# A change to a kernel

A Trainium2 kernel in raw Bass. Each change is traced through the code before it is run; then its result is given, and at the end why.

## The inputs

From the reference program:

~~~python
kernel_name = 'mk_gnn_ffn_d1_gnn_r32_29fac0'
~~~

The reference program's inputs, by name, type and shape:

~~~text
x: float32 [3125, 256]
src: int32 [50000]
dst: int32 [50000]
edge_weight: float32 [50000]
L0_gnn_W: float32 [256, 256]
L0_gnn_b: float32 [256]
L0_ffn_sW1: float32 [256, 256]
L0_ffn_sb1: float32 [256]
L0_ffn_sW2: float32 [256, 128]
L0_ffn_sb2: float32 [128]
L0_ffn_sW3: float32 [128, 256]
L0_ffn_sb3: float32 [256]
L0_ffn_eW1: float32 [4, 256, 128]
L0_ffn_eb1: float32 [4, 128]
L0_ffn_eW2: float32 [4, 128, 64]
L0_ffn_eb2: float32 [4, 64]
L0_ffn_eW3: float32 [4, 64, 256]
L0_ffn_eb3: float32 [4, 256]
L0_ffn_gW: float32 [256, 4]
L0_ffn_gb: float32 [4]
~~~

## The kernel

This version passes the check below. Parts that the changes do not touch are left out, as marked.

~~~python
from collections import namedtuple
from contextlib import ExitStack
import concourse.bass as bass
from concourse import mybir
P = 128
F32 = mybir.dt.float32
I32 = mybir.dt.int32
ALU = mybir.AluOpType
ACT = mybir.ActivationFunctionType
AX_X = mybir.AxisListType.X
LN_EPS = 1e-5
N_NODES, N_EDGES, D = 3125, 50000, 256
KD = D // P
N_TILES = -(-N_NODES // P)
TAIL = N_NODES - (N_TILES - 1) * P
PAIR = 2 * P
N_CHUNKS = -(-N_EDGES // P)
TAIL_EDGES = N_EDGES - (N_CHUNKS - 1) * P
STEP = 8
COLS = 392
# ... lines 21 to 23 left out
MARGIN = 28
G_TILES = 18
G_NODES = G_TILES * P
G_CHUNKS = -(-(G_NODES + MARGIN) // STEP)
SLOT = 32
TRIPLE = 3
BATCH = 12
QUADS = 3
N_BATCHES = -(-G_CHUNKS // BATCH)
# ... lines 33 to 39 stand in the diff
WIN = 5
HI = N_TILES
GROUP = 4
BLOCK = 16
STEPS_A, STEPS_B, LOOK = 7, 8, 12
THRESH = STEPS_A * STEPS_B
PADDED = 408
# ... lines 47 to 50 left out
DENSE = [Unit("D", 0, 18, 2, PAIR), Unit("D", 1, 20, 2, PAIR), Unit("D", 2, 22, 1, P),
         Unit("D", 3, 23, 2, P + TAIL)]
WINDOWS = [-(-u.tok // WIN) for u in DENSE]
LOADED = [-(-n // GROUP) * GROUP for n in WINDOWS]
REC0 = [sum(LOADED[:v]) for v in range(len(DENSE))]
N_WINDOWS = sum(LOADED)
assert N_EDGES == N_NODES * P // STEP and max(WINDOWS) < THRESH
def chunk_at(b, pos):
    order = [TRIPLE * g + i for i in range(TRIPLE) for g in range(4)]
    order = [j for j in order if b * BATCH + j < G_CHUNKS]
    return order[pos]
def batch_size(b):
    return min(BATCH, G_CHUNKS - b * BATCH)
def quad(b, i):
    return [(pos, chunk_at(b, pos)) for pos in range(batch_size(b)) if chunk_at(b, pos) % TRIPLE == i]
def batches_of(u):
    lo, hi = u.tile * P, u.tile * P + u.tok
    step = STEP * BATCH
    return [b for b in range(N_BATCHES) if step * b - BELOW < hi and step * b - BELOW + REACH > lo]
def users_of(b):
    return [u for u in GATHERED if b in batches_of(u)]
GROUPS = [(v, g) for v in range(len(DENSE)) for g in range(-(-WINDOWS[v] // GROUP))]
BLOCKS = [(v, t0, min(BLOCK, LOADED[v] - t0)) for v in range(len(DENSE))
          for t0 in range(0, LOADED[v], BLOCK)]
def block_of(v, g):
    return [(w, t0 // BLOCK) for w, t0, _ in BLOCKS].index((v, g * GROUP // BLOCK))
# ... lines 77 to 89 stand in the diff
        pieces += [("mult", v, h) for h in range(HI)]
    names = ("lin", "turn", "l1a", "l1b", "l1c", "l2", "tgt", "spr", "l3")
    waiting = {"G": list(GATHERED), "D": list(DENSE)}
# ... lines 93 to 95 left out
    def after(item, plus=0.0):
        return done[item] + plus if item in done else 1e9
    def quad_ready(b, i):
        t = gather[b, i]
        if i == 0 and b > 0:
            t = max(t, after(("quad", b - 1, QUADS - 1), 0.9))
        if i == 0 and b >= KEEP:
            t = max([t] + [after(("merge", u)) for u in users_of(b - KEEP)])
        return t
    def data_ready(u):
        if u.kind == "G":
            return after(("quad", batches_of(u)[-1], QUADS - 1), 0.9)
        return after(("mult", u.i, HI - 1), 0.9)
    def start_ready(u):
        t = data_ready(u)
        return max(t, after(("lin", units[-1]), 0.8)) if units else t
    def step_ready(name, u):
        q = units.index(u)
        before = units[q - 1] if q else None
        def free(step, plus):
            return after((step, before), plus) if before else 0.0
        return {"lin": lambda: max(after(("merge", u), 0.9) if u.kind == "G" else 0.0, free("lin", 0.8)),
                "turn": lambda: max(after(("lin", u), 3.6), free("tgt", 0.6)),
                "l1a": lambda: max(after(("turn", u), 0.8), free("l2", 1.3)),
                "l1b": lambda: 0.0,
                "l1c": lambda: after(("l1a", u), 1.0),
                "l2": lambda: after(("l1c", u), 1.0),
                "tgt": lambda: after(("l1a", u), 5.0),
                "spr": lambda: max(after(("tgt", u), 0.6), free("l3", 0.8)),
                "l3": lambda: max(after(("spr", u), 1.0), after(("l2", u), 1.9))}[name]()
    def piece_ready(item):
# ... lines 127 to 133 stand in the diff
        if h:
            return 0.0
        t = after(("build", max(k for k, (w, g) in enumerate(GROUPS) if w == v)), 1.0)
        return max(t, after(("lin", DENSE[v - 1]))) if v else t
# ... lines 138 to 149 stand in the diff
            ready.append((quad_ready(*quads[0]), 0, ("quad",) + quads[0]))
        for rank, (u, left) in enumerate(open_units):
            ready.append((step_ready(left[0], u), 2 + rank, (left[0], u)))
        if len(open_units) < 2:
            for u in [waiting[kind][0] for kind in "DG" if waiting[kind]]:
                ready.append((start_ready(u), 1, ("merge" if u.kind == "G" else "lin", u)))
        if pieces:
            ready.append((piece_ready(pieces[0]), 9, pieces[0]))
        now = max(now, min(r[0] for r in ready))
        _, _, item = min((r for r in ready if r[0] <= now), key=lambda r: (r[1], r[0]))
        name, of = item[0], item[1]
        if name == "quad":
            quads.pop(0)
        elif name in ("build", "mult"):
            pieces.pop(0)
        elif of not in units:
            units.append(of)
            waiting[of.kind].pop(0)
            open_units.append((of, list(names if name == "merge" else names[1:])))
# ... lines 169 to 172 left out
        begin, now = now, now + cost(item)
        done[item] = now
# ... lines 175 to 214 left out
        elif name == "l2":
            put("act", now + 0.1, "h2", of)
        elif name == "tgt":
            put("dve", now + 0.1, "turned", of)
        elif name == "spr":
            put("dve", max(now + 0.1, done[("l2", of)] + 1.0), "weigh", of)
        elif name == "l3":
            put("dve", now + 0.1, "finish", of)
    return {e: [item for _, _, item in sorted(o, key=lambda r: r[:2])] for e, o in orders.items()}, units
# ... lines 224 to 226 left out
def build(nc, x, src, src_tail, dst, dst_tail, nxt, nxt_tail, wgt, wgt_tail, rec, gnn_wt, gnn_b, sw1,
          ew1, b1, sw2, ew2, b2, sw3, ew3, b3, gate_w, gate_b, out, force_general=False):
    table = nc.dram_tensor("normalised_rows", [N_NODES, D], F32)
    assert UNITS[0].tok == PAIR and len(UNITS) == len(GATHERED) + len(DENSE)
    with ExitStack() as ctx:
        def sb(name, shape, dt=F32):
            return ctx.enter_context(nc.sbuf_tensor(name, shape, dt))
        def bank(name):
            return ctx.enter_context(nc.psum_tensor(name, [P, 512], F32))
        def sem(name):
            return ctx.enter_context(nc.semaphore(name))
        x_sb = sb("x_sb", [P, N_TILES, D])
        xn_all = sb("xn_all", [P, N_TILES, D])
        stats0 = sb("stats0", [P, N_TILES, 6])
        mv0 = sb("mv0", [P, N_TILES, 2])
# ... lines 242 to 254 stand in the diff
        dst_f = sb("dst_f", [P, PADDED])
        w_all = sb("w_all", [P, COLS])
        starts = sb("starts", [P, COLS])
        rel = sb("rel", [P, BASES, TRIPLE])
        posn = sb("posn", [P, N_BATCHES])
        faults = sb("faults", [P, 8])
        fault = sb("fault", [P, 1])
        worst = sb("worst", [1, 1])
        flag = sb("flag", [1, 1], I32)
        steps5 = sb("steps5", [P, THRESH])
        thresholds = sb("thresholds", [P, THRESH])
        smaller_n = sb("smaller_n", [P, len(DENSE), THRESH])
        begin_f = sb("begin_f", [P, len(DENSE), THRESH])
        begin_d = sb("begin_d", [P, THRESH])
        begin_i = sb("begin_i", [P, len(DENSE), THRESH], I32)
        rows = sb("rows", [P, ROW_SLOTS, D])
        select = sb("select", [P, RING, BATCH, SLOT])
        windows = sb("windows", [P, KEEP, D])
        place = sb("place", [P, KEEP, REACH])
        records = sb("records", [P, N_WINDOWS + GROUP, 3], I32)
        hi_i = sb("hi_i", [P, N_WINDOWS], I32)
        lo_i = sb("lo_i", [P, N_WINDOWS], I32)
# ... lines 277 to 279 left out
        low_1h = sb("low_1h", [P, RING, GROUP, P])
        high_1h = sb("high_1h", [P, RING, GROUP, HI])
        node_1h = sb("node_1h", [P, RING, GROUP, WIN])
        high_node = sb("high_node", [P, RING, GROUP, HI, WIN])
        dense = sb("dense", [P, HI, max(WINDOWS) * WIN])
# ... lines 285 to 290 stand in the diff
        top_row = sb("top_row", [P, P])
        ones = sb("ones", [P, P])
        before = sb("before", [P, E, E])
# ... lines 294 to 337 left out
        agg_all = xn_all[:, :, :].rearrange("p t d -> p (t d)").rearrange("p (k n) -> p k n", k=KD)
        gen_select = select[:, :, :, :].rearrange("p r j n -> p (r j n)")[:, 0:GEN * P].rearrange(
            "p (j n) -> p j n", j=GEN)
        src_now = sb("src_now", [P, GEN], I32)
# ... lines 342 to 350 left out
        def by_half(t):
            return t[:, :].rearrange("p (k n) -> p k n", k=2)
        LG = 0
# ... lines 354 to 362 stand in the diff
        s_filled = sem("s_filled")
        s_const = sem("s_const")
        s_stats0 = sem("s_stats0")
        s_var0 = sem("s_var0")
        s_std0 = sem("s_std0")
# ... lines 368 to 381 stand in the diff
        s_rel = sem("s_rel")
        s_posn = sem("s_posn")
        s_smaller = sem("s_smaller")
        s_smaller_n = sem("s_smaller_n")
        s_counted = sem("s_counted")
# ... lines 387 to 392 stand in the diff
        s_flag = sem("s_flag")
        s_table = sem("s_table")
        s_rows = [sem(f"s_rows{j}") for j in range(RING * QUADS)]
        s_used = [sem(f"s_used{j}") for j in range(RING * QUADS)]
# ... lines 397 to 401 left out
        s_records = [sem(f"s_records{i}") for i in range(len(BLOCKS))]
# ... lines 403 to 414 left out
        steps_of_unit = (
            "lin x1 stats var std rstd xn turned xt logits logit top low ex total inv gate gtop "
            "ahead tied tied_before glow gex order rank kept ktotal kinv mix mix_turned mixt "
            "h1a h1b h1 l2 h2 spread mixed end y").split()
# ... lines 419 to 421 left out
        s_gen_rows = [sem(f"s_gen_rows{j}") for j in range(GEN)]
        s_gen_idx = sem("s_gen_idx")
        s_gen_rel = sem("s_gen_rel")
# ... lines 425 to 432 stand in the diff
            return [min(unit.tok - t * P, P) for t in range(unit.T)]
        def stores_of(unit):
            return 1 if unit.tok % P == 0 else 2
# ... lines 436 to 438 left out
            return sum(unit.kind == "G" for unit in UNITS[:n])
        def rows_wait(b, i):
# ... lines 441 to 447 stand in the diff
                                 x[t0 * P:(t0 + n) * P, :].rearrange("(t p) d -> p t d", p=P)
                                 ).then_inc(s_x[g], 16)
# ... lines 450 to 461 stand in the diff
                v, t0, n = BLOCKS[i]
                if t0 == 0:
                    sp.wait_ge(s_begin_i, v + 1)
                with sp.Fori(0, n, GROUP) as t:
                    _, begins = nc.values_load_multi_w_load_instructions(
                        begin_i[0:1, v, bass.ds(t + t0, GROUP)], engines=[sp.engine], min_val=0,
                        max_val=N_EDGES - P)
                    for k, at in enumerate(begins):
                        sp.dma_start(records[:, bass.ds(t + (REC0[v] + t0 + k), 1), :].rearrange(
                            "p t c -> p (t c)"), rec[bass.ds(at, P), :]).then_inc(s_records[i], 16)
# ... lines 472 to 485 left out
            def store(n):
                unit = UNITS[n]
                sp.wait_ge(s["y"], n + 1)
                whole, at = unit.tok // P, unit.tile * P
                sp.dma_start(out[at:at + whole * P, :].rearrange("(t p) d -> p t d", p=P),
                             u.y[:, 0:whole, :]).then_inc(s_out, 16)
# ... lines 492 to 503 stand in the diff
                store(n)
            sp.wait_ge(s_out, 16 * stores_before(len(UNITS)))
            for i in range(len(BLOCKS)):
                sp.wait_ge(s_records[i], 16 * BLOCKS[i][2])
        @block.gpsimd
        def _(pool):
            pool.iota(starts[:, :], pattern=[[STEP, COLS]], base=-MARGIN, channel_multiplier=0,
# ... lines 511 to 523 left out
                               channel_multiplier=-64).then_inc(s_const, 1)
            pool.wait_ge(s_const, 6)
# ... lines 526 to 546 stand in the diff
                    for j in range(GEN):
                        pool.indirect_dma_start(
                            rows[:, j, :], None, table[:, :],
# ... lines 550 to 559 stand in the diff
                                rows[:, b % RING * BATCH + pos, :], None, table[:, :],
                                bass.IndirectOffsetOnAxis(ap=src_all[:, c:c + 1], axis=0)
                            ).then_inc(s_rows[slot], 16)
        @block.scalar
        def _(act):
# ... lines 565 to 592 stand in the diff
                act.activation(std0[0:r, t0:t0 + n], mv0[0:r, t0:t0 + n, 1], ACT.Sqrt,
                               bias=eps[0:r, :]).then_inc(s_std0, 1)
# ... lines 595 to 607 stand in the diff
                if b >= KEEP:
                    act.wait_ge(s_merged, 1 + max(unit.i for unit in users_of(b - KEEP)))
# ... lines 610 to 622 left out
            def copy_sums(n):
# ... lines 624 to 630 left out
                if n >= 2:
                    act.wait_ge(s["lin"], n - 1)
                act.activation(sums[n % 2][:, :, 0:unit.tok], by_half(from_ps)[:, :, 0:unit.tok],
                               ACT.Copy).then_inc(s_copied[unit.kind], 1)
            def deviation(q):
                T, n = UNITS[q].T, q + 1
                act.wait_ge(s["var"], n)
                act.activation(u.std[q % 2][:, 0:T], u.mv[q % 2][:, 0:T, 1], ACT.Sqrt,
                               bias=eps[:, :]).then_inc(s["std"], 1)
# ... lines 640 to 654 left out
            def relu1(q, k):
                tok, n = UNITS[q].tok, q + 1
                if k == 0 and q:
                    act.wait_ge(s["l2"], q)
# ... lines 659 to 664 left out
            def relu2(q):
                tok, n = UNITS[q].tok, q + 1
                act.wait_ge(s["l2"], n)
                if q:
                    act.wait_ge(s["end"], q)
                act.activation(u.h2[:, 0, 0:tok], u.hid_ps[1][:, 0:tok], ACT.Relu,
                               bias=b2_sb[:, 0:1])
# ... lines 672 to 676 left out
            act.wait_ge(s_flag, 1)
# ... lines 678 to 709 left out
        def _(pe):
            pe.wait_ge(s_pad, 2)
            pe.wait_ge(s_edge, 1)
            pe.matmul(u.tok_ps[:, 0:BASES], top_row[:, :],
                      dst_f[:, 0:BASES * TRIPLE:TRIPLE], start=True, stop=True).then_inc(s_base, 1)
            for v in range(len(DENSE)):
# ... lines 716 to 721 left out
            pe.wait_ge(s_flag, 1)
            def select_quad(b, i):
                if i == 0:
# ... lines 725 to 733 stand in the diff
                    g = j // TRIPLE
                    final = b * BATCH + j + 1 == G_CHUNKS or i == TRIPLE - 1
                    last = pe.matmul(window_ps[SLOT * g:SLOT * (g + 1), 0:D],
                                     select[:, b % RING, j, :],
                                     rows[:, b % RING * BATCH + pos, :], start=(i == 0), stop=final)
                last.then_inc(s_used[slot], 1)
            def merge(n):
                unit = UNITS[n]
                mine = batches_of(unit)
# ... lines 743 to 747 left out
                for b in mine:
                    full = P if batch_size(b) == BATCH else SLOT * len(quad(b, 0))
                    at = STEP * BATCH * b - BELOW
# ... lines 751 to 770 left out
            def multiply(v, h):
                if h == 0:
                    pe.wait_ge(s_build_copied, sum(w <= v for w, _ in GROUPS))
# ... lines 774 to 783 left out
            def linear(q, ready, count):
# ... lines 785 to 795 left out
                last.then_inc(s["lin"], 1)
            def turn(q):
# ... lines 798 to 826 left out
            def layer2(q):
# ... lines 828 to 836 left out
                last.then_inc(s["l2"], 1)
# ... lines 838 to 888 left out
            with pe.Else():
                for name, what, *more in ORDER["pe"]:
# ... lines 891 to 903 left out
                    elif name == "l1a":
                        logits(q)
                        layer1(q, 0)
                    elif name == "l1b":
                        layer1(q, 1)
                    elif name == "l1c":
                        layer1(q, 2)
                    elif name == "l2":
                        layer2(q)
                    elif name == "tgt":
                        turn_gates(q)
                    elif name == "spr":
# ... lines 916 to 919 left out
        def _(dve):
# ... lines 921 to 923 left out
            dve.memset(dst_i[:, N_CHUNKS - 1:COLS], N_NODES - 1)
            dve.memset(nxt_i[:, N_CHUNKS - 1:COLS], N_NODES - 1)
            dve.memset(src_all[:, N_CHUNKS - 1:COLS], N_NODES - 1)
            dve.memset(w_all[:, N_CHUNKS - 1:COLS], 0.0)
            dve.memset(eps[:, :], LN_EPS)
# ... lines 929 to 939 stand in the diff
                r = P if n == 4 else TAIL
                dve.wait_ge(s_x[g], 16)
                for t in range(t0, t0 + n):
                    last = dve.bn_stats(stats0[0:r, t, :], x_sb[0:r, t, :])
                last.then_inc(s_stats0, 1)
                dve.wait_ge(s_stats0, g + 1)
                for t in range(t0, t0 + n):
                    last = dve.bn_aggr(mv0[0:r, t, :], stats0[0:r, t, :])
                last.then_inc(s_var0, 1)
            def reciprocals(g):
                t0, n = groups[g]
                r = P if n == 4 else TAIL
                dve.wait_ge(s_std0, g + 1)
                dve.reciprocal(rstd0[0:r, t0:t0 + n], std0[0:r, t0:t0 + n]).then_inc(s_rstd0, 1)
                dve.wait_ge(s_rstd0, g + 1)
# ... lines 955 to 967 stand in the diff
                                  ALU.mult).then_inc(s_steps5, 1)
            def count_smaller(v):
                first = DENSE[v].tile * P
                if v:
                    dve.wait_ge(s_smaller_n, v)
                else:
                    dve.wait_ge(s_edge, 1)
                    dve.wait_ge(s_steps5, 1)
                dve.tensor_scalar(thresholds[:, :], steps5[:, :], float(first), None,
                                  ALU.add).then_inc(s_smaller, 1)
                dve.wait_ge(s_smaller, 2 * v + 1)
                cols = dst_f[:, first // STEP - 4:PADDED]
                banded = bass.AP(cols.tensor, cols.offset,
                                 [list(cols.ap[0]), [STEPS_A * 0 + 5, STEPS_A], [0, STEPS_B], [1, LOOK]])
                limits = thresholds[:, :].rearrange("p (a b) -> p a b", a=STEPS_A).unsqueeze(3)
                dve.tensor_tensor(smaller[:, :, :].rearrange("p (a b) i -> p a b i", a=STEPS_A), banded,
                                  limits.to_broadcast([P, STEPS_A, STEPS_B, LOOK]),
                                  ALU.is_lt).then_inc(s_smaller, 1)
                dve.wait_ge(s_smaller, 2 * v + 2)
                dve.tensor_reduce(smaller_n[:, v, :], smaller[:, :, :], AX_X,
                                  ALU.add).then_inc(s_smaller_n, 1)
            def begin_windows(v):
                first = DENSE[v].tile * P
# ... lines 991 to 997 stand in the diff
                    scalar=float(P * 5),
# ... lines 999 to 1015 stand in the diff
                    "p (w t) -> p w t", t=TRIPLE),
                    u.tok_ps[:, 0:BASES].unsqueeze(2).to_broadcast([P, BASES, TRIPLE]),
                    ALU.subtract).then_inc(s_rel, 1)
                for g in range(4):
                    quarter = slice(SLOT * g, SLOT * (g + 1))
                    last = dve.tensor_scalar(
# ... lines 1022 to 1112 stand in the diff
                shape = [P, n, SLOT]
                dve.tensor_tensor(chosen, iota[:, 0:SLOT].unsqueeze(1).to_broadcast(shape),
                                  rel[:, :, :].rearrange("p w t -> p (w t)")[:, c].unsqueeze(
                                      2).to_broadcast(shape), ALU.is_equal).then_inc(s_match, 1)
                dve.wait_ge(s_match, b + 1)
                dve.tensor_tensor(chosen, chosen, w_all[:, c].unsqueeze(2).to_broadcast(shape),
                                  ALU.mult).then_inc(s_select, 1)
# ... lines 1120 to 1126 left out
            def split_records(i):
                v, t0, n = BLOCKS[i]
                c = slice(REC0[v] + t0, REC0[v] + t0 + n)
# ... lines 1130 to 1140 left out
                dve.scalar_tensor_tensor(out=wn_f[:, c], in0=wn_f[:, c], scalar=float(DENSE[v].tile * P),
                                         in1=steps5[:, t0:t0 + n], op0=ALU.subtract,
                                         op1=ALU.subtract).then_inc(s_parts, 1)
            def onehots(k):
# ... lines 1145 to 1148 left out
                if k >= RING:
                    dve.wait_ge(s_built, k - RING + 1)
# ... lines 1151 to 1159 left out
                dve.tensor_tensor(node, node, records[:, c, 2].bitcast(F32).unsqueeze(2).to_broadcast(
                    [P, n, WIN]), ALU.mult).then_inc(s_node_1h, 1)
# ... lines 1162 to 1165 left out
                dve.tensor_tensor(high_node[:, r, 0:n, :, :], high.unsqueeze(3).to_broadcast(both),
                                  node.unsqueeze(2).to_broadcast(both), ALU.mult).then_inc(s_onehot, 1)
            def add_bias(q):
                unit = UNITS[q]
                if q == 0:
                    dve.wait_ge(s_w, 16 * N_LOADS)
                    dve.wait_ge(s_normed, len(groups))
# ... lines 1173 to 1175 left out
            def residual(q):
                unit, T, n = UNITS[q], UNITS[q].T, q + 1
                dve.wait_ge(s_resid, n)
                dve.wait_ge(s["lin"], n)
# ... lines 1180 to 1183 left out
                dve.tensor_tensor(x1[:, 0:T, :], by_half(gathered_ps)[:, 0:T, :],
                                  x_sb[:, unit.tile:unit.tile + T, :], ALU.add).then_inc(s["x1"], 1)
# ... lines 1186 to 1193 left out
            def normalise(q):
                T, n, x1 = UNITS[q].T, q + 1, u.x1[q % 2]
                dve.wait_ge(s["std"], n)
                dve.reciprocal(u.rstd[q % 2][:, 0:T], u.std[q % 2][:, 0:T]).then_inc(s["rstd"], 1)
# ... lines 1198 to 1206 left out
            def route(q):
# ... lines 1208 to 1215 left out
                dve.tensor_reduce(u.top[R], u.logit[R], AX_X, ALU.max).then_inc(s["top"], 1)
                dve.wait_ge(s["top"], n)
                dve.tensor_tensor(u.low[R], u.logit[R], wide(u.top, T),
                                  ALU.subtract).then_inc(s["low"], 1)
            def rank(q):
# ... lines 1221 to 1224 left out
                dve.tensor_reduce(u.total[R], u.ex[R], AX_X, ALU.add).then_inc(s["total"], 1)
                dve.wait_ge(s["total"], n)
                dve.reciprocal(u.inv[R], u.total[R]).then_inc(s["inv"], 1)
                dve.wait_ge(s["inv"], n)
                dve.tensor_tensor(u.gate[R], u.ex[R], wide(u.inv, T), ALU.mult).then_inc(s["gate"], 1)
                dve.wait_ge(s["gate"], n)
                dve.tensor_reduce(u.gtop[R], u.gate[R], AX_X, ALU.max).then_inc(s["gtop"], 1)
# ... lines 1232 to 1235 left out
                dve.tensor_tensor(u.glow[R], u.gate[R], wide(u.gtop, T),
                                  ALU.subtract).then_inc(s["glow"], 1)
                dve.tensor_tensor(u.tied[R], b, a, ALU.is_equal).then_inc(s["tied"], 1)
                dve.wait_ge(s["tied"], n)
                dve.tensor_tensor(u.tied[R], u.tied[R],
                                  before[:, :, :].unsqueeze(1).to_broadcast(two),
                                  ALU.mult).then_inc(s["tied_before"], 1)
# ... lines 1243 to 1246 left out
                dve.tensor_reduce(u.rank[R], u.ahead[R], AX_X, ALU.add).then_inc(s["rank"], 1)
            def mix(q):
# ... lines 1249 to 1252 left out
                dve.scalar_tensor_tensor(out=u.kept[R], in0=u.rank[R], scalar=1.5, in1=u.gex[R],
                                         op0=ALU.is_lt, op1=ALU.mult).then_inc(s["kept"], 1)
                dve.wait_ge(s["kept"], n)
                dve.tensor_reduce(u.ktotal[R], u.kept[R], AX_X, ALU.add).then_inc(s["ktotal"], 1)
                dve.wait_ge(s["ktotal"], n)
                dve.reciprocal(u.kinv[R], u.ktotal[R]).then_inc(s["kinv"], 1)
# ... lines 1259 to 1261 left out
                dve.tensor_tensor(u.mix[:, 0:T, 0:E], u.kept[R], wide(u.kinv, T),
                                  ALU.mult).then_inc(s["mix"], 1)
# ... lines 1264 to 1270 left out
            def weigh(q):
# ... lines 1272 to 1274 left out
                dve.tensor_tensor(u.h2[:, 1:3, 0:tok], u.h2[:, 1:3, 0:tok],
                                  by_half(u.tok_ps)[:, :, 0:tok], ALU.mult).then_inc(s["mixed"], 1)
# ... lines 1277 to 1283 left out
            def fetch_sums(q):
                unit = UNITS[q]
                if q >= 2:
                    dve.wait_ge(s["lin"], q - 1)
                at = unit.tile * P
                dve.tensor_copy(sums[q % 2][:, :, 0:unit.tok],
                                agg_all[:, :, at:at + unit.tok]).then_inc(s_combined, 1)
            with dve.If(dve.value_load(flag[0:1, 0:1], min_val=0, max_val=1)):
                dve.wait_ge(s_src, 16 * 2)
                dve.wait_ge(s_table, 16 * len(groups))
                dve.memset(agg_all[:, :, :], 0.0).then_inc(s_gen_add, 1)
                with dve.Fori(0, COLS // GEN) as g:
                    dve.wait_ge(s_gen_add, g * N_TILES + 1)
                    c = bass.ds(g * GEN, GEN)
                    dve.tensor_copy(w_now[:, :], w_all[:, c])
                    dve.tensor_copy(rel_now[:, :], dst_f[:, c]).then_inc(s_gen_rel, 1)
                    dve.tensor_copy(src_now[:, :], src_all[:, c]).then_inc(s_gen_idx, 1)
                    with dve.Fori(0, N_TILES) as t:
# ... lines 1302 to 1304 left out
                        for j in range(GEN):
                            last = dve.tensor_scalar(gen_select[:, j, :], iota[:, 0:P],
                                                     rel_now[:, j:j + 1], w_now[:, j:j + 1],
                                                     ALU.is_equal, ALU.mult)
                        last.then_inc(s_gen_sel, 1)
                        dve.wait_ge(s_gen_sel, step)
                        dve.tensor_scalar(rel_now[:, :], rel_now[:, :], float(P), None,
                                          ALU.subtract).then_inc(s_gen_rel, 1)
                        dve.wait_ge(s_gen_sum, step)
                        so_far = agg_all[:, :, bass.ds(t * P, P)]
                        dve.tensor_tensor(so_far, so_far, agg_ps[:, :, 0:P],
                                          ALU.add).then_inc(s_gen_add, 1)
                dve.wait_ge(s_gen_add, (COLS // GEN) * N_TILES + 1)
# ... lines 1318 to 1357 left out
def kernel(x, src, dst, edge_weight, L0_gnn_W, L0_gnn_b, L0_ffn_sW1, L0_ffn_sb1, L0_ffn_sW2,
# ... lines 1359 to 1369 left out
    src, dst, edge_weight = np.asarray(src), np.asarray(dst), np.asarray(edge_weight)
# ... lines 1371 to 1395 left out
~~~

## The check

Each version is built for the chip and then run in the instruction-level simulator with its race detector on. The run must end, and the outputs must be finite and agree with the reference within bounds. A version can fail by a data race, a semaphore race, a deadlock, NaN or inf, wrong values, a read of memory that it has not written, or a refusal by the build. The simulator fills memory that was never written with NaN and refuses most reads of bytes that still belong to an earlier tile.

## Change 1, to the kernel above

~~~diff
--- before.py
+++ after.py
@@ -33,7 +33,6 @@
 BASES = 4 * N_BATCHES
 BELOW = MARGIN
 REACH = STEP * (BATCH - 1) + 2 * MARGIN + STEP
-RAW_BATCHES = 3
 RING = 3
 KEEP = 6
 ROW_SLOTS = RING * BATCH
@@ -77,13 +76,11 @@
 def schedule():
     orders = {n: [] for n in ("pe", "act", "dve")}
     done, units = {}, []
-    now, clock, gather = 42.0, 2.0, {}
+    now, clock, gather = 33.0, 36.0, {}
     quads = [(b, i) for b in range(N_BATCHES) for i in range(QUADS)]
     for b, i in quads:
-        if (b, i) == (RAW_BATCHES, 0):
-            clock = 48.0
         clock += 1.25 * len(quad(b, i))
-        gather[b, i] = clock + 3.0 if b >= RAW_BATCHES else 40.0
+        gather[b, i] = clock + 3.0
     pieces = []
     for v in range(len(DENSE)):
         pieces += [("build", k) for k, (w, g) in enumerate(GROUPS) if w == v]
@@ -127,7 +124,7 @@
         if item[0] == "build":
             k = item[1]
             v, g = GROUPS[k]
-            t = 24.0 + 0.65 * (REC0[v] + g // 4 * BLOCK + BLOCK)
+            t = 16.0 + 0.65 * (REC0[v] + g // 4 * BLOCK + BLOCK)
             t = max(t, after(("build", k - 1), 1.6)) if k else t
             return max(t, after(("mult", v - 1, HI - 1))) if v and g == 0 else t
         _, v, h = item
@@ -138,12 +135,12 @@
     def cost(item):
         name = item[0]
         if name in ("quad", "build"):
-            return 0.5 if name == "quad" else 0.95
+            return 0.63 if name == "quad" else 1.13
         u = DENSE[item[1]] if name == "mult" else item[1]
         half = u.tok / PAIR
-        return {"mult": 0.86 * half, "merge": 0.5 * len(batches_of(u)), "lin": 1.72 * half,
-                "turn": 0.44 * half, "l1a": 2.2 * half, "l1b": 1.75 * half, "l1c": 1.75 * half,
-                "l2": 1.9 * half, "tgt": 0.25, "spr": 0.86 * half, "l3": 3.2 * half}[name]
+        return {"mult": 0.86 * half, "merge": 0.5 * len(batches_of(u)), "lin": 1.88 * half,
+                "turn": 0.65 * half, "l1a": 2.75 * half, "l1b": 1.75 * half, "l1c": 1.75 * half,
+                "l2": 1.95 * half, "tgt": 0.35, "spr": 1.15 * half, "l3": 4.5 * half}[name]
     while quads or pieces or open_units or waiting["G"] or waiting["D"]:
         ready = []
         if quads:
@@ -242,13 +239,7 @@
         std0 = sb("std0", [P, N_TILES])
         rstd0 = sb("rstd0", [P, N_TILES])
         shift0 = sb("shift0", [P, N_TILES])
-        row_stats = sb("row_stats", [P, ROW_SLOTS, 6])
-        row_mv = sb("row_mv", [P, ROW_SLOTS, 2])
-        row_std = sb("row_std", [P, ROW_SLOTS])
-        row_rstd = sb("row_rstd", [P, ROW_SLOTS])
-        row_shift = sb("row_shift", [P, ROW_SLOTS])
         eps = sb("eps", [P, 1])
-        src_first = sb("src_first", [P, RAW_BATCHES * BATCH], I32)
         src_all = sb("src_all", [P, COLS], I32)
         dst_i = sb("dst_i", [P, COLS], I32)
         nxt_i = sb("nxt_i", [P, COLS], I32)
@@ -285,6 +276,7 @@
         dense_flat = dense[:, :, :].rearrange("p h n -> p (h n)")
         away, wrong = dense_flat[:, 0:COLS], dense_flat[:, COLS:2 * COLS]
         smaller = dense_flat[:, 2 * COLS:2 * COLS + THRESH * LOOK].rearrange("p (n i) -> p n i", i=LOOK)
+        shifted = dense_flat[:, 4 * COLS:4 * COLS + G_CHUNKS]
         ident = sb("ident", [P, P])
         iota = sb("iota", [P, REACH])
         part = sb("part", [P, 1])
@@ -354,9 +346,9 @@
         MT = P
         groups = [(4 * g, 4) for g in range(6)] + [(N_TILES - 1, 1)]
         s_x = [sem(f"s_x{g}") for g in range(len(groups))]
-        s_first_src = sem("s_first_src")
         s_edges = sem("s_edges")
         s_nxt = sem("s_nxt")
+        s_wgt = sem("s_wgt")
         s_src = sem("s_src")
         s_w = sem("s_w")
         s_pad = sem("s_pad")
@@ -368,14 +360,6 @@
         s_rstd0 = sem("s_rstd0")
         s_shift0 = sem("s_shift0")
         s_normed = sem("s_normed")
-        s_normed_v = sem("s_normed_v")
-        s_row_stats = sem("s_row_stats")
-        s_row_var = sem("s_row_var")
-        s_row_std = sem("s_row_std")
-        s_row_rstd = sem("s_row_rstd")
-        s_row_shift = sem("s_row_shift")
-        s_row_normed = sem("s_row_normed")
-        s_row_normed_v = sem("s_row_normed_v")
         s_edge = sem("s_edge")
         s_steps5 = sem("s_steps5")
         s_base = sem("s_base")
@@ -387,6 +371,8 @@
         s_begin = sem("s_begin")
         s_begin_i = sem("s_begin_i")
         s_check = sem("s_check")
+        s_top_row = sem("s_top_row")
+        s_faults = sem("s_faults")
         s_fault = sem("s_fault")
         s_fault_t = sem("s_fault_t")
         s_worst = sem("s_worst")
@@ -425,8 +411,6 @@
         s_gen_sel = sem("s_gen_sel")
         s_gen_sum = sem("s_gen_sum")
         s_gen_add = sem("s_gen_add")
-        ACT_TILES = (3, 3, 3, 2, 2, 2, 1)
-        ACT_ROWS = 10
         N_LOADS = 13
         block = ctx.enter_context(nc.Block())
         def rows_of(unit):
@@ -441,7 +425,6 @@
             return 16 * sum(len(quad(c, i)) for c in range(b % RING, b + 1, RING))
         @block.sync
         def _(sp):
-            sp.dma_start(src_first[:, :], src[:, 0:RAW_BATCHES * BATCH]).then_inc(s_first_src, 16)
             for g, (t0, n) in enumerate(groups):
                 if n == 4:
                     sp.dma_start(x_sb[:, t0:t0 + n, :],
@@ -450,12 +433,12 @@
                     if g == 0:
                         sp.dma_start(dst_i[:, 0:N_CHUNKS - 1], dst).then_inc(s_edges, 16)
                     if g == 1:
-                        sp.dma_start(w_all[:, 0:N_CHUNKS - 1], wgt).then_inc(s_edges, 16)
                         sp.dma_start(nxt_i[:, 0:N_CHUNKS - 1], nxt).then_inc(s_nxt, 16)
                 else:
                     sp.wait_ge(s_pad, 1)
                     sp.dma_start(x_sb[0:TAIL, t0, :], x[t0 * P:N_NODES, :]).then_inc(s_x[g], 16)
             sp.dma_start(src_all[:, 0:N_CHUNKS - 1], src).then_inc(s_src, 16)
+            sp.dma_start(w_all[:, 0:N_CHUNKS - 1], wgt).then_inc(s_wgt, 16)
             def load(dst_ap, src_ap):
                 sp.dma_start(dst_ap, src_ap).then_inc(s_w, 16)
             def load_records(i):
@@ -492,12 +475,13 @@
                 if whole < unit.T:
                     sp.dma_start(out[N_NODES - TAIL:N_NODES, :],
                                  u.y[0:TAIL, whole, :]).then_inc(s_out, 16)
-            load_records(0)
+            for i in range(4):
+                load_records(i)
             load_weights()
             stored = 0
-            for i in range(1, len(BLOCKS)):
+            for i in range(4, len(BLOCKS)):
                 load_records(i)
-                if i in (3, 5, 7, 8, 9):
+                if i in (5, 7, 8, 9):
                     store(stored)
                     stored += 1
             for n in range(stored, len(UNITS)):
@@ -526,21 +510,31 @@
             pool.affine_select(out=owner[:, :, :], in_=owner[:, :, :], compare_op=ALU.is_ge,
                                fill=0.0, base=63, pattern=[[-P, 2], [-1, P]],
                                channel_multiplier=64).then_inc(s_const, 1)
-            pool.wait_ge(s_first_src, 16)
-            for b in range(RAW_BATCHES):
-                for i in range(QUADS):
-                    for pos, j in quad(b, i):
-                        c = b * BATCH + j
-                        pool.indirect_dma_start(
-                            rows[:, b * BATCH + pos, :], None, x[:, :],
-                            bass.IndirectOffsetOnAxis(ap=src_first[:, c:c + 1], axis=0)
-                        ).then_inc(s_rows[b * QUADS + i], 16)
+            cols = slice(0, N_CHUNKS)
+            pool.wait_ge(s_edge, 1)
+            pool.tensor_tensor(away[:, cols], dst_f[:, cols], starts[:, cols],
+                               ALU.subtract).then_inc(s_check, 1)
+            pool.wait_ge(s_nxt, 16 * 2)
+            pool.tensor_copy(wrong[:, cols], nxt_i[:, cols]).then_inc(s_check, 1)
+            pool.wait_ge(s_check, 1)
+            pool.tensor_scalar(away[:, cols], away[:, cols], MARGIN + 3.5, None,
+                               ALU.subtract).then_inc(s_check, 1)
+            pool.wait_ge(s_check, 2)
+            pool.tensor_tensor(wrong[:, cols], dst_f[:, cols], wrong[:, cols],
+                               ALU.subtract).then_inc(s_check, 1)
+            pool.wait_ge(s_check, 3)
+            pool.tensor_tensor(away[:, cols], away[:, cols], away[:, cols],
+                               ALU.mult).then_inc(s_check, 1)
+            pool.wait_ge(s_rel, 1)
+            pool.tensor_scalar(shifted[:, :], rel[:, :, :].rearrange("p w t -> p (w t)")[:, 0:G_CHUNKS],
+                               (SLOT - 1) / 2, None, ALU.subtract).then_inc(s_check, 1)
+            pool.wait_ge(s_check, 6)
+            pool.tensor_tensor(shifted[:, :], shifted[:, :], shifted[:, :],
+                               ALU.mult).then_inc(s_check, 1)
             pool.wait_ge(s_src, 16 * 2)
             pool.wait_ge(s_table, 16 * len(groups))
             pool.wait_ge(s_flag, 1)
             with pool.If(pool.value_load(flag[0:1, 0:1], min_val=0, max_val=1)):
-                pool.wait_ge(s_row_normed, RAW_BATCHES)
-                pool.wait_ge(s_row_normed_v, RAW_BATCHES)
                 with pool.Fori(0, COLS // GEN) as g:
                     pool.wait_ge(s_gen_idx, g + 1)
                     pool.sem_inc(s_held["pool"], 1)
@@ -550,10 +544,11 @@
                             bass.IndirectOffsetOnAxis(ap=src_now[:, j:j + 1], axis=0)
                         ).then_inc(s_gen_rows[j], 16)
             with pool.Else():
-                for b in range(RAW_BATCHES, N_BATCHES):
+                for b in range(N_BATCHES):
                     for i in range(QUADS):
                         slot = b % RING * QUADS + i
-                        pool.wait_ge(s_used[slot], b // RING)
+                        if b >= RING:
+                            pool.wait_ge(s_used[slot], b // RING)
                         for pos, j in quad(b, i):
                             c = b * BATCH + j
                             pool.indirect_dma_start(
@@ -565,28 +560,17 @@
             last_chunk = slice(N_CHUNKS - 1, N_CHUNKS)
             act.wait_ge(s_pad, 1)
             act.dma_start(dst_i[0:TAIL_EDGES, last_chunk], dst_tail).then_inc(s_edges, 16)
-            act.dma_start(w_all[0:TAIL_EDGES, last_chunk], wgt_tail).then_inc(s_edges, 16)
+            act.dma_start(w_all[0:TAIL_EDGES, last_chunk], wgt_tail).then_inc(s_wgt, 16)
             act.dma_start(nxt_i[0:TAIL_EDGES, last_chunk], nxt_tail).then_inc(s_nxt, 16)
             act.dma_start(src_all[0:TAIL_EDGES, last_chunk], src_tail).then_inc(s_src, 16)
             def store_table(g):
                 t0, n = groups[g]
                 act.wait_ge(s_normed, g + 1)
-                act.wait_ge(s_normed_v, min(g + 1, 6))
                 if n == 4:
                     act.dma_start(table[t0 * P:(t0 + n) * P, :].rearrange("(t p) d -> p t d", p=P),
                                   xn_all[:, t0:t0 + n, :]).then_inc(s_table, 16)
                 else:
                     act.dma_start(table[t0 * P:N_NODES, :], xn_all[0:TAIL, t0, :]).then_inc(s_table, 16)
-            def normalise_rows(b):
-                c = slice(b * BATCH, (b + 1) * BATCH)
-                act.wait_ge(s_row_var, b + 1)
-                act.activation(row_std[:, c], row_mv[:, c, 1], ACT.Sqrt,
-                               bias=eps[:, :]).then_inc(s_row_std, 1)
-                act.wait_ge(s_row_shift, b + 1)
-                for j in range(b * BATCH, b * BATCH + ACT_ROWS):
-                    last = act.activation(rows[:, j, :], rows[:, j, :], ACT.Identity,
-                                          bias=row_shift[:, j:j + 1], scale=row_rstd[:, j:j + 1])
-                last.then_inc(s_row_normed, 1)
             for g, (t0, n) in enumerate(groups):
                 r = P if n == 4 else TAIL
                 act.wait_ge(s_var0, g + 1)
@@ -595,13 +579,11 @@
                 if g:
                     store_table(g - 1)
                 act.wait_ge(s_shift0, g + 1)
-                for t in range(t0, t0 + ACT_TILES[g]):
+                for t in range(t0, t0 + n):
                     last = act.activation(xn_all[0:r, t, :], x_sb[0:r, t, :], ACT.Identity,
                                           bias=shift0[0:r, t:t + 1], scale=rstd0[0:r, t:t + 1])
                 last.then_inc(s_normed, 1)
             store_table(len(groups) - 1)
-            for b in range(RAW_BATCHES):
-                normalise_rows(b)
             def copy_windows(b):
                 full = P if batch_size(b) == BATCH else SLOT * len(quad(b, 0))
                 act.wait_ge(s_used[b % RING * QUADS + QUADS - 1], b // RING + 1)
@@ -725,9 +707,6 @@
                     pe.wait_ge(s_select, b + 1)
                     if b:
                         pe.wait_ge(s_windows, b)
-                    if b < RAW_BATCHES:
-                        pe.wait_ge(s_row_normed, b + 1)
-                        pe.wait_ge(s_row_normed_v, b + 1)
                 slot = b % RING * QUADS + i
                 pe.wait_ge(s_rows[slot], rows_wait(b, i))
                 for pos, j in quad(b, i):
@@ -929,11 +908,11 @@
             dve.memset(xn_all[:, N_TILES - 1, :], 0.0)
             dve.memset(x_sb[:, N_TILES - 1, :], 0.0).then_inc(s_pad, 1)
             dve.memset(dst_f[:, N_CHUNKS:PADDED], FAR)
-            dve.memset(top_row[:, :], 0.0).then_inc(s_check, 1)
+            dve.memset(top_row[:, :], 0.0).then_inc(s_top_row, 1)
             dve.memset(ones[:, :], 1.0)
             dve.memset(faults[:, :], -1.0)
             dve.memset(u.mix[:, :, :], 1.0)
-            dve.wait_ge(s_check, 1)
+            dve.wait_ge(s_top_row, 1)
             dve.memset(top_row[0:1, :], 1.0).then_inc(s_pad, 1)
             def statistics(g):
                 t0, n = groups[g]
@@ -955,13 +934,8 @@
                 dve.scalar_tensor_tensor(out=shift0[0:r, t0:t0 + n], in0=mv0[0:r, t0:t0 + n, 0],
                                          scalar=-1.0, in1=rstd0[0:r, t0:t0 + n],
                                          op0=ALU.mult, op1=ALU.mult).then_inc(s_shift0, 1)
-                for t in range(t0 + ACT_TILES[g], t0 + n):
-                    last = dve.tensor_scalar(xn_all[:, t, :], x_sb[:, t, :], mv0[:, t, 0:1],
-                                             rstd0[:, t:t + 1], ALU.subtract, ALU.mult)
-                if n > ACT_TILES[g]:
-                    last.then_inc(s_normed_v, 1)
             def edge_floats():
-                dve.wait_ge(s_edges, 16 * 4)
+                dve.wait_ge(s_edges, 16 * 2)
                 dve.tensor_copy(dst_f[:, 0:N_CHUNKS], dst_i[:, 0:N_CHUNKS]).then_inc(s_edge, 1)
                 dve.wait_ge(s_const, 3)
                 dve.tensor_scalar(steps5[:, :], iota[:, 0:THRESH], float(WIN), None,
@@ -991,7 +965,7 @@
                 skipped = float(P * (first // STEP - 4))
                 dve.wait_ge(s_counted, v + 1)
                 if v:
-                    dve.wait_ge(s_begin, 3 * v)
+                    dve.wait_ge(s_begin, 4 * v)
                 dve.scalar_tensor_tensor(
                     out=begin_f[:, v, :].rearrange("p (a b) -> p a b", a=STEPS_A),
                     in0=iota[:, 0:STEPS_A].unsqueeze(2).to_broadcast([P, STEPS_A, STEPS_B]),
@@ -999,17 +973,18 @@
                     in1=u.hid_ps[v % 2][:, v * THRESH:(v + 1) * THRESH].rearrange(
                         "p (a b) -> p a b", a=STEPS_A),
                     op0=ALU.mult, op1=ALU.add).then_inc(s_begin, 1)
-                dve.wait_ge(s_begin, 3 * v + 1)
+                dve.wait_ge(s_begin, 4 * v + 1)
                 dve.tensor_scalar(begin_i[:, v, :], begin_f[:, v, :], skipped, float(N_EDGES - P),
                                   ALU.add, ALU.min).then_inc(s_begin_i, 1)
                 n = WINDOWS[v]
                 dve.tensor_tensor(begin_d[:, 0:n], begin_f[:, v, 1:n + 1], begin_f[:, v, 0:n],
                                   ALU.subtract).then_inc(s_begin, 1)
-                dve.wait_ge(s_begin, 3 * v + 2)
+                dve.wait_ge(s_begin, 4 * v + 2)
                 dve.tensor_scalar(begin_d[:, 0:n], begin_d[:, 0:n], float(P), None,
                                   ALU.subtract).then_inc(s_begin, 1)
-                dve.wait_ge(s_begin, 3 * v + 3)
-                dve.tensor_reduce(faults[:, 3 + v:4 + v], begin_d[:, 0:n], AX_X, ALU.max)
+                dve.wait_ge(s_begin, 4 * v + 3)
+                dve.tensor_reduce(faults[:, 3 + v:4 + v], begin_d[:, 0:n], AX_X,
+                                  ALU.max).then_inc(s_begin, 1)
             def edge_places():
                 dve.wait_ge(s_base, 1)
                 dve.tensor_tensor(rel[:, :, :], dst_f[:, 0:BASES * TRIPLE].rearrange(
@@ -1022,91 +997,61 @@
                         posn[quarter, :], u.tok_ps[quarter, g:BASES:4], part[quarter, :],
                         float(BELOW - SLOT * g), ALU.add, ALU.add)
                 last.then_inc(s_posn, 1)
-                dve.scalar_tensor_tensor(out=away[:, 0:N_CHUNKS], in0=dst_f[:, 0:N_CHUNKS], scalar=MARGIN + 3.5,
-                                         in1=starts[:, 0:N_CHUNKS], op0=ALU.subtract,
-                                         op1=ALU.subtract).then_inc(s_check, 1)
-                dve.wait_ge(s_rel, 1)
-                dve.tensor_scalar(wrong[:, 0:G_CHUNKS],
-                                  rel[:, :, :].rearrange("p w t -> p (w t)")[:, 0:G_CHUNKS],
-                                  (SLOT - 1) / 2, None, ALU.subtract).then_inc(s_check, 1)
                 dve.wait_ge(s_posn, 1)
                 dve.scalar_tensor_tensor(out=posn[:, :], in0=iota[:, 0:N_BATCHES],
                                          scalar=-float(STEP * BATCH), in1=posn[:, :],
                                          op0=ALU.mult, op1=ALU.add).then_inc(s_posn, 1)
-                dve.wait_ge(s_check, 2)
-                dve.tensor_reduce(faults[:, 0:1], away[:, 0:N_CHUNKS], AX_X, ALU.max, apply_absolute_value=True)
-                dve.wait_ge(s_check, 3)
-                dve.tensor_reduce(faults[:, 1:2], wrong[:, 0:G_CHUNKS], AX_X, ALU.max,
-                                  apply_absolute_value=True).then_inc(s_check, 1)
-                dve.wait_ge(s_nxt, 16 * 2)
-                dve.wait_ge(s_check, 4)
-                dve.tensor_copy(away[:, 0:N_CHUNKS], nxt_i[:, 0:N_CHUNKS]).then_inc(s_check, 1)
-                dve.wait_ge(s_check, 5)
-                dve.tensor_tensor(wrong[:, 0:N_CHUNKS], dst_f[:, 0:N_CHUNKS], away[:, 0:N_CHUNKS],
-                                  ALU.subtract).then_inc(s_check, 1)
-                dve.wait_ge(s_check, 6)
-                dve.tensor_reduce(faults[:, 2:3], wrong[:, 0:N_CHUNKS], AX_X, ALU.max).then_inc(s_check, 1)
-                dve.tensor_scalar(faults[:, 0:1], faults[:, 0:1], MARGIN + 3.5, None, ALU.subtract)
-                dve.tensor_scalar(faults[:, 1:2], faults[:, 1:2], (SLOT - 1) / 2, None,
-                                  ALU.subtract).then_inc(s_check, 1)
+            def edge_faults():
+                dve.wait_ge(s_check, 7)
+                dve.tensor_reduce(faults[:, 0:1], away[:, 0:N_CHUNKS], AX_X, ALU.max)
+                dve.tensor_reduce(faults[:, 1:2], shifted[:, :], AX_X, ALU.max)
+                dve.tensor_reduce(faults[:, 2:3], wrong[:, 0:N_CHUNKS], AX_X,
+                                  ALU.max).then_inc(s_faults, 1)
+                dve.wait_ge(s_faults, 1)
+                dve.tensor_scalar(faults[:, 0:1], faults[:, 0:1], (MARGIN + 3.5) ** 2, None, ALU.subtract)
+                dve.tensor_scalar(faults[:, 1:2], faults[:, 1:2], ((SLOT - 1) / 2) ** 2, None,
+                                  ALU.subtract).then_inc(s_faults, 1)
             def choose_path():
-                dve.wait_ge(s_check, 8)
+                dve.wait_ge(s_faults, 2)
+                dve.wait_ge(s_begin, 4 * len(DENSE))
                 dve.tensor_reduce(fault[:, :], faults[:, :], AX_X, ALU.max).then_inc(s_fault, 1)
                 dve.wait_ge(s_fault_t, 1)
                 dve.tensor_reduce(worst[:, :], u.mid_ps[0:1, 0:P], AX_X, ALU.max).then_inc(s_worst, 1)
                 dve.wait_ge(s_worst, 1)
                 dve.tensor_scalar(flag[:, :], worst[:, :], -1.0e9 if force_general else 0.25, None,
                                   ALU.is_gt).then_inc(s_flag, 1)
-            def row_statistics(b):
-                c = slice(b * BATCH, (b + 1) * BATCH)
-                for i in range(QUADS):
-                    dve.wait_ge(s_rows[b * QUADS + i], rows_wait(b, i))
-                    for pos, _ in quad(b, i):
-                        j = b * BATCH + pos
-                        last = dve.bn_stats(row_stats[:, j, :], rows[:, j, :])
-                last.then_inc(s_row_stats, 1)
-                dve.wait_ge(s_row_stats, b + 1)
-                for j in range(b * BATCH, (b + 1) * BATCH):
-                    last = dve.bn_aggr(row_mv[:, j, :], row_stats[:, j, :])
-                last.then_inc(s_row_var, 1)
-            def row_shifts(b):
-                c = slice(b * BATCH, (b + 1) * BATCH)
-                dve.wait_ge(s_row_std, b + 1)
-                dve.reciprocal(row_rstd[:, c], row_std[:, c]).then_inc(s_row_rstd, 1)
-                dve.wait_ge(s_row_rstd, b + 1)
-                dve.scalar_tensor_tensor(out=row_shift[:, c], in0=row_mv[:, c, 0], scalar=-1.0,
-                                         in1=row_rstd[:, c], op0=ALU.mult,
-                                         op1=ALU.mult).then_inc(s_row_shift, 1)
-                for j in range(b * BATCH + ACT_ROWS, (b + 1) * BATCH):
-                    last = dve.tensor_scalar(rows[:, j, :], rows[:, j, :], row_mv[:, j, 0:1],
-                                             row_rstd[:, j:j + 1], ALU.subtract, ALU.mult)
-                last.then_inc(s_row_normed_v, 1)
             statistics(0)
             edge_floats()
             count_smaller(0)
             statistics(1)
+            reciprocals(0)
             begin_windows(0)
-            reciprocals(0)
             statistics(2)
             reciprocals(1)
             edge_places()
-            for g in range(3, len(groups)):
-                statistics(g)
-                reciprocals(g - 1)
-                if g < 6:
-                    count_smaller(g - 2)
-                    begin_windows(g - 2)
-            reciprocals(len(groups) - 1)
-            row_statistics(0)
+            statistics(3)
+            reciprocals(2)
+            count_smaller(1)
+            statistics(4)
+            reciprocals(3)
+            begin_windows(1)
+            statistics(5)
+            reciprocals(4)
+            count_smaller(2)
+            statistics(6)
+            reciprocals(5)
+            reciprocals(6)
+            count_smaller(3)
+            begin_windows(2)
+            edge_faults()
+            begin_windows(3)
             choose_path()
-            row_shifts(0)
-            for b in range(1, RAW_BATCHES):
-                row_statistics(b)
-                row_shifts(b)
             def selectors(b):
                 if b >= RING:
                     for i in range(QUADS):
                         dve.wait_ge(s_used[b % RING * QUADS + i], b // RING)
+                elif b == 0:
+                    dve.wait_ge(s_wgt, 16 * 2)
                 n = batch_size(b)
                 c = slice(b * BATCH, b * BATCH + n)
                 chosen = select[:, b % RING, 0:n, :]
~~~

### Trace

1. The hunks in order.
 - RAW_BATCHES goes. The schedule constants change: `now, clock = 33.0, 36.0`, gather times, build times and costs.
 - SBUF: the row statistics and `src_first` go. `shifted`, a view in `dense`, arrives.
 - Semaphores: `s_first_src`, `s_normed_v` and `s_row_*` go. `s_wgt`, `s_top_row` and `s_faults` come.
 - SP: the `w_all` load moves behind `src_all`. Record blocks 0 to 3 precede the weights, and the stores follow blocks 5, 7, 8, 9.
 - Pool: seven check operations replace 36 raw gathers. All batches gather from `table`.
 - ACT: it normalises every tile, and `normalise_rows` is gone. PE: two waits are gone.
 - DVE: `s_edges` target 32, four `s_begin` increments per unit, `edge_faults`, a new prologue order, an `s_wgt` wait in `selectors`.

2. Space and aliasing. `max(WINDOWS)` is 52, so `dense` holds 25*52*5 = 6500 words per partition. `away` is 0:392, `wrong` 392:784, `smaller` 784:1456. G_CHUNKS = ceil(2332/8) = 292, so `shifted` is 1568:1860. Nothing overlaps and it fits. SBUF use shrinks.

3. Pool `s_check` by hand: `away` difference 1, `wrong` copy 2, `away` shift 3, `wrong` difference 4, `away` square 5, `shifted` 6, its square 7. Waits: 1 before the shift, 2 before the difference, 3 before the square, 6 before the `shifted` square. Each names the producer of the bytes read. Can a later increment meet an early wait? The Trainium skill calls the GpSimd queue FIFO per core, and an instruction completes when all cores are done, so the increments come in order. All increments are Pool's own, since the `top_row` memset moved to `s_top_row`.

4. Pool operands. `dst_f[:, 0:391]` is written before `s_edge` 1, which Pool waits for. `nxt_i` has two DMAs and the wait is 32; the padding memset precedes `s_pad`, which gates the tail DMA. `starts` is Pool's first iota, ahead of `pool.wait_ge(s_const, 6)`; which increment follows it is left out. `rel` is behind `pool.wait_ge(s_rel, 1)`. All operands are SBUF, none PSUM; fp32 subtract and multiply and an int-to-fp32 copy are elementwise operations.

5. Does the flag keep its value? Old: |x| - 31.5; new: x² - 31.5². x is a half-integer, exact in fp32 here, so a value within range gives at most 0 and the next one up gives far above 0.25. The padded last chunk has 3124 - 3092 - 31.5 = 0.5. `shifted` compares with 15.5² in the same manner. The third column is unchanged. The fast path stays chosen.

6. `faults` columns. The three reduces precede `s_faults` 1, the two corrections precede 2. `choose_path` waits `s_faults` 2 and `s_begin` 16. For v=0 the increments are 1, 2, 3, 4, and v=1 waits 4 then 5, 6, 7; v=3 ends at 16. The counts agree. Column 7 keeps -1.

7. The old `dve.wait_ge(s_rel, 1)` is gone, yet `selectors` reads `rel` on DVE, and the skill says DVE order alone does not make a read safe. `edge_faults` waits `s_check` 7, and Pool raised that after waiting on `s_rel`, so a chain exists before any selector.

8. Later writes into `dense` need all scratch reads over. PE and DVE go past the flag only after `choose_path`, which follows the reduces by `s_faults`; `act.wait_ge(s_flag, 1)` stands too. Closed for ACT, PE and DVE alike.

9. Counting banks: `u.hid_ps[v % 2]`. New order: count 0, begin 0, count 1, begin 1, count 2, count 3, begin 2, begin 3. PE's v=2 write to bank 0 needs the third `s_smaller_n`, after begin 0 has read. PE's v=3 write to bank 1 needs the fourth, after begin 1. During begin 2 (bank 0) PE may write only bank 1. Part of the PE loop is left out, but these orders suffice. `smaller` is reused behind `dve.wait_ge(s_smaller_n, v)`, `begin_d` behind `4 * v`.

10. ACT and DVE prologue. ACT for g: variance, std, store g-1, shift, all tiles, `s_normed`. DVE runs statistics(g) before reciprocals(g-1). At the end, reciprocals(5) lets ACT finish group 5 and produce std 6, then reciprocals(6) runs. No cycle. `s_normed` reaches 7, `s_table` 112. `edge_places` waits for PE's base, which needs only `s_pad` 2 and `s_edge`. Pool's `s_check` 7 needs nothing behind the flag.

11. Weights. `w_all` has two DMAs on `s_wgt`, and `selectors(0)` waits 32. The general branch's `dve.tensor_copy(w_now[:, :], w_all[:, c])` shows waits on `s_src`, `s_table` and `s_gen_add` only. That is a latent hole: `s_src` does not order SP's `w_all` load, which is issued after `src_all`. By step 5 this branch is not run with these inputs.

12. Gathers. Slots for b = 0, 1, 2 are fresh. b = 3 waits `s_used` 1, b = 24 waits 8. `rows_wait` counts all chunks of a slot, and each now gets 16 from table gathers. PE reads behind `s_rows`; normalised rows come from `table`, so the removed normalise waits have nothing left to guard.

13. Could SP's stores deadlock against builds in PE's order? Blocks: 0 to 3 for v=0, 4 to 7 for v=1, 8 and 9 for v=2, 10 to 12 for v=3. Schedule: builds of v=0 run from 33 to about 67, the 25 multiplies follow. The first gathered unit's batches 0 to 2 arrive at 36+45+3 = 84, so it opens near 85.5, while about 17 multiplies are done. Its `l3` falls near 116. Multiplies have the lowest priority and end near 97; v=1 builds have the same priority and are at block 4 at most when that `l3` starts. `store(0)` after block 5 is safe.

14. Next units: D0 from about 101 to 143, where `store(1)` follows block 7, all of v=1. G1 needs batch 5 (129) and opens near 131; v=2 builds wait for the v=1 multiply, near 175, so blocking block 9 is harmless. The fourth unit ends near 206 with v=2 loaded; v=3 builds come near 210 or later. `store(3)` after block 9 is safe. `UNITS[0].tok == PAIR` holds with either candidate. The placement of `selectors` and `onehots` in the DVE order is in left-out lines.

15. Weighing. No certain fault appears. The unguarded `w_all` read is confined to an untaken branch. The riskiest new access is DVE's reduce over Pool-written `away`, `wrong` and `shifted`, closed by `dve.wait_ge(s_check, 7)`. Remaining doubt lies with the regenerated order and the store positions. A pass is forecast.

Verdict before the run: it passes the check (chance of passing: 84 in 100).

### Result

The version failed with a data race.

~~~text
RaceCondition: Single-core race (core 0)
READ(flag) without proper synchronization with prior op WRITE(flag) which is DVE instruction #128, but this READ is only synchronized with DVE instructions through #127.
Prior Instruction I-6103 : DVE TensorScalarPtr wait:S[s_worst]>=1 out=[dt.int32@flag_set:[[1, 1], [1, 1]]] in=[dt.float32@worst_set:[[1, 1], [1, 1]], 0.25] op0=AluOpType.is_gt reverse0=False op1=AluOpType.bypass reverse1=False apply_transpose=False is_tensor_scalar_addr=False is_scalar_tensor_tensor=False is_tensor_tensor_scan=False negate_second_output=False  update:S[s_flag]++1
Current Instruction I-6105 : DVE TensorLoad out=[R[DVE_tmp_load_flag_6104]] in=[dt.int32@flag_set:[[1, 1], [1, 1]]] 
~~~

## Trying a fix

The message sets the DVE's load of `flag` (I-6105) against DVE instruction #128 (I-6103), the compare that writes `flag`. The load is ordered only through #127, which fits the compare's own `s_worst` wait. `choose_path` increments `s_flag`, but the DVE never waits for it. ACT, PE and Pool do. In the old prologue `row_statistics(1)` followed `choose_path`, incremented `s_row_stats` and waited for 2, which ordered the compare before `dve.value_load`. The change removed those calls, so `choose_path()` now ends the prologue. The repair can wait for `s_flag` 1 before the load; directly ahead of `dve.If` is the place used on the other engines. A second read left without its wait is the general branch's `w_all` copy: `wgt` moved to `s_wgt`, so 32 is awaited there too.

~~~diff
--- before.py
+++ after.py
@@ -1234,6 +1234,8 @@
                 dve.tensor_copy(sums[q % 2][:, :, 0:unit.tok],
                                 agg_all[:, :, at:at + unit.tok]).then_inc(s_combined, 1)
+            dve.wait_ge(s_flag, 1)
             with dve.If(dve.value_load(flag[0:1, 0:1], min_val=0, max_val=1)):
                 dve.wait_ge(s_src, 16 * 2)
+                dve.wait_ge(s_wgt, 16 * 2)
                 dve.wait_ge(s_table, 16 * len(groups))
                 dve.memset(agg_all[:, :, :], 0.0).then_inc(s_gen_add, 1)
~~~

The compare is the only printed increment of `s_flag`, so the wait for 1 covers its write before the load. It depends on nothing later and cannot deadlock. Both `wgt` loads need only `s_pad`, so the wait for 32 is met on either branch. No space is added. The failed run stopped before the fast branch, so the regenerated order, the store positions and a wait missing from left-out DVE lines remain untested; they carry most of the doubt. Chance of passing: 84 in 100.

The patched version passed the check.

The run confirms that the wait for `s_flag` removes the race and that the regenerated order ends with right values in the simulator; the patched version was not run on a chip. The patch cures the fault and gives up no part of the change. The `s_wgt` wait sits in the branch not taken, so no run tested it. "directly ahead of `dve.If` is the place used on the other engines" is printed for Pool only: after `pe.wait_ge(s_flag, 1)` come definitions, and ACT's branch is left out.

## Why change 1 failed

The deciding rule, that DVE order alone does not make a read of a DVE result safe, is in the message, and the Trainium skill's VectorE page agrees. Before the change the first cover was `row_shifts(0)`: it issued a DVE `reciprocal` with `.then_inc(s_row_rstd, 1)` after the flag write and waited on `s_row_rstd`.

The skill's PSUM page adds that the sequencer waits only for dispatch. A chip could likely load a stale `flag`, which no printed line initialises, and DVE could take another branch than the other engines (not run).

The trace in hindsight. Step 8's conclusion about `dense` holds, since DVE had waited on `s_faults` before it wrote the flag. Its premise "PE and DVE go past the flag only after `choose_path`" was where the fault slipped by: for DVE that is program order only, not completion of the flag write. Step 7 had just used the right rule for `rel`, asking which wait replaced a removed one, but did not ask it of `flag`.

The deleted `row_shifts(0)`, with its `dve.wait_ge(s_row_rstd, b + 1)`, and the printed `dve.value_load` with no wait before it showed the gap. Step 12 was right that the removed normalise waits had no gathered rows left to guard, but no step asked what the deleted DVE functions' own waits had ordered on DVE. Step 15's "No certain fault appears" and its forecast of a pass were wrong. It put the remaining doubt in the regenerated order and the store positions, both of which passed in the patched version.

Step 11 found a second gap, the general branch reading `w_all` without a wait on `s_wgt`. Setting the gap aside because the branch is untaken also presumed that DVE reads a valid flag.

To carry over. When a change deletes work in which an engine waited on semaphores, check each later access by that engine, a `value_load` included, for an earlier conflicting access that only those waits had ordered, be it by the same engine or by another.
